# A change to a kernel

A Trainium2 kernel in raw Bass. Each change is traced through the code before it is run; then its result is given, and at the end why.

## The inputs

The reference program's inputs, by name, type and shape:

~~~text
x: float32 [2, 192, 64, 64]
L0_conv_w_qkv: float32 [576, 192]
L0_conv_b_qkv: float32 [576]
L0_conv_w_dw: float32 [576, 1, 3, 3]
L0_conv_b_dw: float32 [576]
L0_conv_w_proj: float32 [192, 192]
L0_conv_b_proj: float32 [192]
L0_conv_temperature: float32 [4, 1, 1]
L1_conv_ln_w: float32 [192]
L1_conv_ln_b: float32 [192]
L1_conv_Wq: float32 [192, 192]
L1_conv_Wk: float32 [192, 192]
L1_conv_Wv: float32 [192, 192]
L1_conv_w1: float32 [1]
L1_conv_w2: float32 [1]
~~~

## The kernel

This version passes the check below. Parts that the changes do not touch are left out, as marked.

~~~python
from contextlib import ExitStack
import concourse.bass as bass
from concourse import mybir
F32 = mybir.dt.float32
F16 = mybir.dt.float16
F32R = mybir.dt.float32r
ALU = mybir.AluOpType
ACT = mybir.ActivationFunctionType
AX_X = mybir.AxisListType.X
B, C, HH, WW = 2, 192, 64, 64
N = HH * WW
HEADS, HD = 4, 48
CT, CP = 2, 96
P = 128
HALF = 64
KR = HALF + HD
CH = 512
NCH = N // CH
KT = N // P
NB = 1024
NBL = N // NB
# ... lines 22 to 24 left out
SPLIT = 256.0
# ... lines 26 to 49 left out
def layer0(nc, x, z_dram, w_qkv, vecs, temperature, consts, ss_dram, rn_dram, den_dram, o_dram):
    with ExitStack() as ctx:
        def sb(name, shape, dt=F32, scope=None):
            return (scope or ctx).enter_context(nc.sbuf_tensor(name, shape, dt))
        def psum(name, shape):
            return ctx.enter_context(nc.psum_tensor(name, shape, F32))
        def sem(name):
            return ctx.enter_context(nc.semaphore(name))
# ... lines 58 to 69 left out
        mhalf = sb("mhalf", [P, 2, KT])
# ... lines 71 to 112 left out
        ps_s = psum("ps_s", [P, 2, NB])
# ... lines 114 to 125 left out
        powed = sem("powed")
# ... lines 127 to 167 left out
        FAR = 5
        NCONST = 3
        with nc.Block() as block:
            @block.sync
            def _(sp):
# ... lines 173 to 179 left out
                sp.dma_start(temp[:, :], temperature.partition_broadcast(P)).then_inc(const_in, 16)
# ... lines 181 to 192 left out
                def denominators(g, j):
                    at = NBL * g + j
                    sp.wait_ge(acc_free, at + 3)
                    sp.dma_start(den_dram[bass.ds(g, 1), j * NB:(j + 1) * NB].rearrange("o (h n) -> (o h) n", h=2),
                                 acc_s[HD::HALF, :]).then_inc(den_out, 16)
                    sp.wait_ge(den_out, 16 * (at + 1))
# ... lines 199 to 202 left out
                def store_block(g, j):
# ... lines 204 to 208 left out
                    sp.sem_inc(o_stored, 1)
# ... lines 210 to 217 left out
                def norms_out(k):
# ... lines 219 to 221 left out
                    for h in range(2):
                        sp.dma_start(sq[h * HALF:h * HALF + HD, :],
                                     rn_dram[h:h + 1, :].partition_broadcast(HD)).then_inc(rn_in, 16)
# ... lines 225 to 247 left out
                sp.sem_inc(o_stored, 2)
                sp.sem_inc(rn_in, 32)
# ... lines 250 to 270 left out
                for c in range(4):
                    cols = slice(c * NB, (c + 1) * NB)
                    for h in range(2):
                        sp.dma_start(sq[h * HALF:h * HALF + HD, cols],
                                     rn_dram[h:h + 1, cols].partition_broadcast(HD)).then_inc(rn_first[c], 16)
# ... lines 276 to 326 left out
            def _(pool):
# ... lines 328 to 334 left out
                pool.memset(mhalf[:, :, :], -0.5).then_inc(zero_set, 1)
# ... lines 336 to 338 left out
                def prepare(k, convs):
# ... lines 340 to 344 left out
                    pool.tensor_tensor(nry[:, :, :], nrm[:, :, :], mhalf[:, :, :], ALU.pow).then_inc(powed, 1)
                    for c in range(4):
                        pool.wait_ge(unit_op, 8 * k + 2 * c + 2)
                        pool.tensor_tensor(lo[:, c % 2, :], u[:, :], hi[:, c % 2, :], ALU.subtract).then_inc(lo_done, 1)
                pool.wait_ge(gn_powed, 1)
                pool.wait_ge(gn_pow_asked, 1)
                pool.tensor_tensor(gy[:, :], var[:, :], half_g[:, :], ALU.pow).then_inc(gn_powed, 1)
                pool.wait_ge(zero_set, 3)
                pool.wait_ge(root_asked, 1)
                pool.tensor_tensor(root[:, :], root[:, :], half_t[:, :], ALU.pow).then_inc(rooted, 1)
                pool.wait_ge(gn1_op, 6)
                pool.tensor_tensor(gy1[:, :], var1[:, :], half_g[:, :], ALU.pow).then_inc(gn1_pow, 1)
# ... lines 357 to 361 left out
                pool.tensor_scalar(gt1[:, :], gt1[:, :], -0.5, 1.5, ALU.mult, ALU.add).then_inc(gn1_pow, 1)
# ... lines 363 to 372 left out
            def _(act):
                def head(slot, g):
                    act.wait_ge(cur_set, g + 1)
                    for a in range(STEPS):
# ... lines 377 to 379 left out
                        act.activation(prob[:, a % PR, :], ps_s[:, a % 2, :], ACT.Exp,
                                       bias=cur[:, slot:slot + 1], scale=1.0 / SPLIT).then_inc(exped, 1)
                def evac_project(slot, c, conv_needed):
# ... lines 383 to 388 left out
                    act.activation(pad[:, rows, 1:WW + 1], ps_h[0:KR, n % 2, :].rearrange("p (r c) -> p r c", c=WW),
                                   ACT.Identity, bias=vec[0:KR, slot, 0:1]).then_inc(help_free, 1)
# ... lines 391 to 394 left out
                def evac_sums(q):
                    n = 8 if q == 0 else 14
                    act.wait_ge(help_full, n + 1)
                    act.activation(ss[:, q, :], ps_h[:, n % 2, :], ACT.Copy).then_inc(help_free, 1)
                def high(c):
# ... lines 400 to 402 left out
                    act.activation(hi[:, c % 2, :], u[:, :], ACT.Copy).then_inc(unit_op, 1)
                def evac_far(c):
                    at = c - FAR
                    act.wait_ge(far_full, at + 1)
                    act.activation(vv[:, c * CH:(c + 1) * CH], ps_s[0:KR, at // 2, at % 2 * CH:(at % 2 + 1) * CH],
                                   ACT.Identity, bias=vec[0:KR, 1, 10:11]).then_inc(far_out, 1)
                act.sem_inc(exped, 2)
                act.wait_ge(gn_op, 10)
                for h in range(2):
                    cols = slice(h * N // 2, (h + 1) * N // 2)
                    act.activation(xin[:, 1, cols], xin[:, 1, cols], ACT.Identity,
                                   bias=shift[:, 1:2], scale=gy[:, 1:2]).then_inc(z_high, 1)
# ... lines 415 to 420 left out
                for tap in range(TAPS):
                    act.activation(diag[:, tap, :], ident[0:KR, 0:KR], ACT.Copy,
                                   scale=vec[0:KR, 1, 1 + tap:2 + tap]).then_inc(diag_set, 1)
# ... lines 424 to 430 left out
                act.activation(away1[:, :], ps_a[0:CP, 1, 0:CT], ACT.Copy, scale=-1.0 / N).then_inc(gn1_op, 1)
# ... lines 432 to 437 left out
                act.activation(var1[:, :], ps_a[0:CP, 1, 8:8 + CT], ACT.Identity, bias=tiny[:, 0:1],
                               scale=1.0 / N).then_inc(gn1_op, 1)
# ... lines 440 to 446 left out
                for t in range(CT):
                    act.activation(shift1[:, t:t + 1], away1[:, t:t + 1], ACT.Copy, scale=gy1[:, t:t + 1]).then_inc(gn1_op, 1)
                act.wait_ge(gn1_op, 8)
                for t in range(CT):
                    act.activation(xin[:, CT + t, :], xin[:, CT + t, :], ACT.Identity,
                                   bias=shift1[:, t:t + 1], scale=gy1[:, t:t + 1]).then_inc(z1_made, 1)
# ... lines 453 to 460 left out
                act.activation(nry[:, :, :], nrm[:, :, :], ACT.Sqrt).then_inc(powed, 1)
# ... lines 462 to 474 left out
            def _(pe):
# ... lines 476 to 531 left out
                for c in range(FAR, 8):
                    at = c - FAR
# ... lines 534 to 622 left out
            def _(dve):
                def full(n):
                    dve.wait_ge(help_full, n + 1)
                def evac_project(slot, c, use):
# ... lines 627 to 629 left out
                    dve.tensor_scalar(pad[:, rows, 1:WW + 1], ps_h[0:KR, bank, :].rearrange("p (r c) -> p r c", c=WW),
                                      vec[0:KR, slot, 0:1], None, ALU.add).then_inc(help_free, 1)
# ... lines 632 to 656 left out
                def norms(k):
                    dve.wait_ge(norm_asked, k + 1)
                    dve.wait_ge(powed, k + 1)
# ... lines 660 to 665 left out
                    dve.scalar_tensor_tensor(out=nry[:, :, :], in0=nrt[:, :, :], scalar=1.5, in1=nry[:, :, :],
                                             op0=ALU.add, op1=ALU.mult).then_inc(norm_op, 1)
# ... lines 668 to 694 left out
                def copy_acc(g, j):
                    dve.wait_ge(pv_done, STEPS * g + KT * (j + 1))
                    dve.wait_ge(o_op, NBL * g + j + 1)
                    dve.tensor_copy(acc_s[:, :], ps_a[:, j % 2, :]).then_inc(acc_free, 1)
                def finish(g, j):
                    at = NBL * g + j
                    dve.wait_ge(acc_free, at + 3)
                    dve.wait_ge(den_in, 32 * (at + 1))
                    dve.reciprocal(rden[:, :], rden[:, :]).then_inc(den_over, 1)
                    dve.wait_ge(den_over, at + 1)
                    dve.wait_ge(o_stored, at + 1)
                    dve.tensor_tensor(o_s[:, j % 2, :], acc_s[:, :], rden[:, :], ALU.mult).then_inc(o_op, 1)
                dve.sem_inc(acc_free, 2)
                dve.sem_inc(o_op, 1)
# ... lines 709 to 728 left out
                dve.tensor_tensor(var[:, :], mv[:, :, 1], dev[:, :], ALU.add).then_inc(gn_asked, 1)
                dve.wait_ge(gn_full, 2)
                dve.wait_ge(gn_asked, 2)
                dve.tensor_scalar(var[:, :], ps_a[0:CP, 0, 8:8 + CT], 1e-5, None, ALU.add).then_inc(gn_pow_asked, 1)
# ... lines 733 to 739 left out
                for h in range(2):
                    cols = slice(h * N // 2, (h + 1) * N // 2)
                    dve.tensor_scalar(xin[:, 0, cols], xin[:, 0, cols], mean[:, 0:1], gy[:, 0:1],
                                      ALU.subtract, ALU.mult).then_inc(z_low, 1)
# ... lines 744 to 749 left out
                dve.tensor_scalar(tabs[:, :], tabs[:, :], -1.0, SAFE, ALU.mult, ALU.add).then_inc(vstep, 1)
# ... lines 751 to 781 left out
                def low(c):
                    dve.wait_ge(unit_op, 2 * c + 2)
                    dve.tensor_tensor(lo[:, c % 2, :], u[:, :], hi[:, c % 2, :], ALU.subtract).then_inc(lo_done, 1)
# ... lines 785 to 790 left out
                dve.wait_ge(powed, 1)
# ... lines 792 to 875 left out
def layer1(nc, x, o_dram, weights, consts, m_dram, r_dram, res_dram, q_dram, out):
    with ExitStack() as ctx:
        def sb(name, shape, dt=F32, scope=None):
            return (scope or ctx).enter_context(nc.sbuf_tensor(name, shape, dt))
        def psum(name, shape):
            return ctx.enter_context(nc.psum_tensor(name, shape, F32))
        def sem(name):
            return ctx.enter_context(nc.semaphore(name))
        QB = 1024
        NQ = N // QB
# ... lines 886 to 892 stand in the diff
        RT = 2 * C // P
        QT = 4
# ... lines 895 to 898 left out
        vb = sb("vb", [P, N])
        rn = sb("rn", [P, N])
        sqr = [vb, rn]
        v_hl = sb("v_hl", [P, KT, 2 * C], F16)
# ... lines 903 to 907 left out
        pvec = sb("pvec", [CP, CT, 3])
# ... lines 909 to 912 left out
        meanm = sb("meanm", [CP, CP])
        ident = sb("ident1", [P, P])
        stats = sb("stats", [CP, CT, NCH, 6])
# ... lines 916 to 924 stand in the diff
        sums = sb("sums", [P, 2, NQ])
        fac = sb("fac", [P, 2, NQ])
# ... lines 927 to 942 left out
        with ExitStack() as first:
            xg = sb("xg", [CP, CT, N], F32, first)
            o_buf = sb("o_buf", [CP, 4, CT, CH], F32, first)
            x_buf = sb("x_buf", [CP, 4, CT, CH], F32, first)
# ... lines 947 to 952 stand in the diff
        at_lo = sb("at_lo", [P, 2, KT, P], F16)
        p_hi = sb("p_hi", [P, N], F16)
# ... lines 955 to 958 left out
        ps_s = psum("ps_s1", [P, 2, QB])
        ps_t = psum("ps_t1", [P, 2, CH])
        ps_o = psum("ps_o1", [P, 2 * CH])
        const_in = sem("const_in1")
        chunk_in = [sem(f"chunk_in{i}") for i in range(4)]
        s_full = sem("s_full")
        s_free = sem("s_free")
# ... lines 966 to 968 left out
        wqk_set = sem("wqk_set")
        pow_asked = sem("pow_asked1")
        powed = sem("powed1")
        g_ready = sem("g_ready")
        g_made = sem("g_made")
        xg_made = sem("xg_made")
# ... lines 975 to 985 stand in the diff
        k_in = [sem(f"k_in{i}") for i in range(2)]
        ph_made = sem("ph_made")
# ... lines 988 to 1007 left out
        ob_made = sem("ob_made")
        res_in = [sem(f"res_in{i}") for i in range(2)]
# ... lines 1010 to 1016 stand in the diff
            def _(sp):
                for dst, src in ((wp, weights["wp"]), (wq, weights["wq"]), (wk, weights["wk"]), (wv, weights["wv"])):
                    sp.dma_start(dst[:, :, :], src).then_inc(const_in, 16)
                sp.dma_start(pvec[:, :, :], weights["pvec"]).then_inc(const_in, 16)
                sp.dma_start(mixw[:, :], weights["mix"].partition_broadcast(P)).then_inc(const_in, 16)
                sp.dma_start(group[:, :], consts["group"]).then_inc(const_in, 16)
                sp.dma_start(meanm[:, :], consts["mean"]).then_inc(const_in, 16)
                sp.dma_start(ident[:, :], consts["ident"]).then_inc(const_in, 16)
                def image(b):
                    if b:
                        sp.wait_ge(w_done, NG * RB * b)
                    for c in range(NCH):
                        s = c % 4
                        if c >= 4:
                            sp.wait_ge(stat, (STAT + NCH) * b + c - 3)
                        cols = slice(c * CH, (c + 1) * CH)
                        for buf, src in ((o_buf, o_dram[b]), (x_buf, x[b])):
                            sp.dma_start(buf[:, s, :, :],
                                         src[:, cols].rearrange("(t p) n -> p t n", p=CP)).then_inc(chunk_in[s], 16)
                    for c in range(NCH):
# ... lines 1037 to 1050 stand in the diff
                        s = c % 2
                        sp.wait_ge(xh_made, NCH * b + c + 1)
                        for tile, to, part, t, frm, n in ((0, 0, 0, 0, 0, 96), (0, 96, 0, 1, 0, 32), (1, 0, 0, 1, 32, 64),
# ... lines 1054 to 1056 left out
                            sp.dma_start(kst[to:to + n, tile, cols], xs[frm:frm + n, s, part, t, :]).then_inc(k_in[s], 16)
                    def store_q(c):
                        cols = slice(c * CH, (c + 1) * CH)
# ... lines 1060 to 1075 left out
                    def load_q(row, s):
                        sp.wait_ge(s_full, b * USE + PRO + NQ * (row - 1))
# ... lines 1078 to 1088 left out
                    def turn_chunk(row, s, c, first=False):
                        cols = slice(c * QB, (c + 1) * QB)
# ... lines 1091 to 1117 left out
                        sp.wait_ge(ot_out[s], 16 * RB // 2 * (b + 1))
                for b in range(B):
                    image(b)
# ... lines 1121 to 1139 stand in the diff
                                           xs[:, c % 2, 0, :, :], ALU.subtract).then_inc(xl_made, 1)
                    def high(row, s, c):
                        if not 0 <= row < RB:
                            return
                        cols = slice(c * QB, (c + 1) * QB)
# ... lines 1145 to 1148 left out
                    def low(row, s, c):
                        if not 0 <= row < RB:
                            return
                        cols = slice(c * QB, (c + 1) * QB)
                        pool.wait_ge(hi_made[c], RB * b + row + 1)
                        pool.tensor_tensor(p_lo[:, cols], prob[s][:, cols], p_hi[:, cols], ALU.subtract).then_inc(lo_made[c], 1)
# ... lines 1155 to 1162 left out
                        slot(t, t % 2)
            @block.scalar
            def _(act):
# ... lines 1166 to 1198 stand in the diff
                        return b or not isinstance(row, int) or row >= n
                    def relu(row, s, c):
                        if not live(row):
                            return
                        cols = slice(c * QB, (c + 1) * QB)
# ... lines 1204 to 1206 left out
                        act.activation(sqr[s][:, cols], neg[:, c, :], ACT.Relu, scale=-1.0).then_inc(relued[c], 1)
                    def square(row, s, c):
                        if not live(row):
                            return
                        cols = slice(c * QB, (c + 1) * QB)
                        act.wait_ge(mx_op, MX * (RB * b + row) + MX)
                        act.wait_ge(relued[c], RB * b + row + 1)
                        act.activation(sqr[s][:, cols], sqr[s][:, cols], ACT.Square, scale=inv[:, s:s + 1]).then_inc(squared[c], 1)
                    def exp_piece(row, s, c):
# ... lines 1216 to 1220 left out
                        act.activation(prob[s][:, c * QB:(c + 1) * QB], neg[:, c, :], ACT.Exp,
                                       bias=nbias[:, s, c:c + 1], scale=-1.0,
                                       accum_out=sums[:, s, c:c + 1]).then_inc(exped[c], 1)
                    def factors(row, s):
# ... lines 1225 to 1227 left out
                        act.activation(fac[:, s, :], nbias[:, s, :], ACT.Exp,
                                       bias=nbmin[:, s:s + 1], scale=-1.0).then_inc(fac_made, 1)
                    def high(row, s, c):
# ... lines 1231 to 1236 left out
                        act.activation(p_hi[:, cols], prob[s][:, cols], ACT.Copy).then_inc(hi_made[c], 1)
# ... lines 1238 to 1263 left out
            def _(pe):
# ... lines 1265 to 1270 left out
                for b in range(B):
                    n = [0]
                    def pair_free():
                        n[0] += 1
                        pe.wait_ge(s_free, b * PRO + n[0])
                        return (n[0] - 1) % 2
                    if b:
                        pe.wait_ge(s_taken, NQ * RB * b)
                    for c in range(NCH):
                        s = c % 4
                        pe.wait_ge(chunk_in[s], 32 * (2 * b + c // 4 + 1))
                        i = pair_free()
                        for o in range(CT):
                            for t in range(CT):
                                ins = pe.matmul(ps_s[0:CP, i, o * CH:(o + 1) * CH], wp[:, t, o * CP:(o + 1) * CP],
                                                o_buf[:, s, t, :], start=(t == 0), stop=(t == CT - 1))
                        ins.then_inc(s_full, 1)
                    if not b:
                        pe.wait_ge(reach_op, REACH)
                        for t in range(CT):
                            pe.matmul(ps_t[0:CP, 0, 0:C], meanm[:, :], g[:, t, 0:C], start=(t == 0), stop=(t == CT - 1))
                        for o in range(CT):
                            for t in range(CT):
                                ins = pe.matmul(ps_t[0:CP, 1, o * 8:o * 8 + 2], g[:, t, o * CP:(o + 1) * CP], meanm[:, 0:2],
# ... lines 1295 to 1299 left out
                                            start=True, stop=True)
                        ins.then_inc(reach_full, 1)
# ... lines 1302 to 1324 stand in the diff
                                ins = pe.matmul(ps_s[0:CP, i, o * CH:(o + 1) * CH], wqk[:, t, o * CP:(o + 1) * CP],
                                                g[:, t, c * CH:(c + 1) * CH], start=(t == 0), stop=(t == CT - 1))
                        ins.then_inc(s_full, 1)
                        i = pair_free()
                        for m in range(4):
                            for t in range(CT):
# ... lines 1331 to 1336 stand in the diff
                            pe.wait_ge(qs_in[s], 16 * (RB // 2 * b + j + 1))
                        if h == 0:
                            if first and c < 2:
                                pe.wait_ge(s_free, b * PRO + 2 + PRO)
                            else:
                                pe.wait_ge(s_taken, NQ * (RB * b + row) + c - 1)
                        cols = slice(u * CH, (u + 1) * CH)
                        terms = [(0, 0), (2, 0), (1, 1), (3, 1), (0, 2)]
                        for t, (qt, ktile) in enumerate(terms):
                            ins = pe.matmul(ps_s[:, c % 2, h * CH:(h + 1) * CH], qs[:, s, qt, :], kst[:, ktile, cols],
                                            start=(t == 0), stop=(t == len(terms) - 1))
                        if h == 1:
                            ins.then_inc(s_full, 1)
                    def weigh_group(row, s, u, first=False):
# ... lines 1351 to 1354 left out
                        for m in range(GR):
                            kt = u * GR + m
                            for t, (a, wide) in enumerate(((at_hi, 2 * C), (at_lo, C))):
                                ins = pe.matmul(ps_o[:, s * CH:s * CH + wide], a[:, s, kt, :], v_hl[:, kt, 0:wide],
                                                start=(kt == 0 and t == 0), stop=(kt == KT - 1 and t == 1))
# ... lines 1360 to 1391 left out
            def _(dve):
                dve.sem_inc(s_free, 2)
# ... lines 1394 to 1403 left out
                dve.tensor_scalar(mix[:, 5:6], mix[:, 5:6], 1e-30, None, ALU.max).then_inc(pow_asked, 1)
                dve.wait_ge(pow_asked, 1)
                dve.wait_ge(powed, 2)
# ... lines 1407 to 1411 left out
                dve.tensor_scalar(wqk[:, :, :], ps_o[0:CP, 0:CT * C].rearrange("p (t c) -> p t c", t=CT), mix[0:CP, 7:8], None,
# ... lines 1413 to 1419 left out
                reach_step(dve.scalar_tensor_tensor(out=reach[:, :, 0:2], in0=pvec[:, :, 1:3], scalar=-1.0, in1=pvec[:, :, 1:3],
                                                    op0=ALU.mult, op1=ALU.max))
                reach_step(dve.scalar_tensor_tensor(out=reach[:, :, 2:3], in0=reach[:, :, 0:1], scalar=FARTHEST,
                                                    in1=reach[:, :, 1:2], op0=ALU.mult, op1=ALU.add))
# ... lines 1424 to 1429 left out
                def fit_weights():
                    dve.wait_ge(reach_full, 1)
                    dve.tensor_scalar(lift[:, :, 0:1], reach[:, :, 2:3], 1e-30, 1.0 / SPAN, ALU.max, ALU.mult)
                    dve.tensor_copy(rrow[:, :], ps_t[:, 1, HALF:HALF + C])
                    reach_step(dve.tensor_scalar(scale_v[:, :], ps_t[0:CP, 0, 0:C], 1e-30, C / SPAN, ALU.max, ALU.mult))
                    dve.reciprocal(lift[:, :, 1:2], lift[:, :, 0:1])
                    dve.reciprocal(scale_v[:, :], scale_v[:, :])
                    reach_step(dve.tensor_tensor(krow[:, :], rrow[:, :], ps_t[:, 0, C:2 * C], ALU.mult))
                    reach_step(dve.tensor_reduce(top[:, 0:1], krow[:, :], AX_X, ALU.max))
                    reach_step(dve.tensor_scalar(top[:, 1:2], top[:, 0:1], 1e-30, 1.0 / SPAN, ALU.max, ALU.mult))
                    dve.reciprocal(top[:, 2:3], top[:, 1:2])
                    reach_step(dve.tensor_scalar(mtmp[:, 0:1], mix[:, 7:8], -GAIN, None, ALU.mult))
                    reach_step(dve.reciprocal(top[:, 3:4], mtmp[:, 0:1]))
                    dve.scalar_tensor_tensor(out=mix[:, 6:7], in0=mix[:, 6:7], scalar=-1.0 / SPAN, in1=top[:, 1:2],
                                             op0=ALU.mult, op1=ALU.mult)
# ... lines 1445 to 1450 stand in the diff
                        dve.scalar_tensor_tensor(out=wv[:, t, :], in0=wv[:, t, :], scalar=lift[:, t, 0:1], in1=scale_v[:, :],
                                                 op0=ALU.mult, op1=ALU.mult)
                        ins = dve.tensor_scalar(unscale[:, t:t + 1], ps_t[0:CP, 1, t * 8:t * 8 + 1], 1e-30, C / SPAN,
                                                ALU.max, ALU.mult)
                    ins.then_inc(wqk_set, 1)
                    dve.wait_ge(wqk_set, 1)
                for b in range(B):
                    n = [0]
                    st = [(STAT + NCH) * b]
                    def full():
                        n[0] += 1
                        dve.wait_ge(s_full, b * USE + n[0])
                        return (n[0] - 1) % 2
# ... lines 1464 to 1467 left out
                    for c in range(NCH):
                        s = c % 4
                        cols = slice(c * CH, (c + 1) * CH)
                        i = full()
                        for t in range(CT):
                            ins = dve.scalar_tensor_tensor(out=xg[:, t, cols], in0=ps_s[0:CP, i, t * CH:(t + 1) * CH],
                                                           scalar=pvec[:, t, 0:1], in1=x_buf[:, s, t, :],
                                                           op0=ALU.add, op1=ALU.add)
                        ins.then_inc(s_free, 1)
                        dve.wait_ge(s_free, b * PRO + 2 + n[0])
                        for t in range(CT):
                            ins = dve.bn_stats(stats[:, t, c, :], xg[:, t, cols])
# ... lines 1480 to 1483 left out
                    stat_step(dve.tensor_copy(gst[:, 0, :], mv[:, :, 0]))
                    dve.wait_ge(f_full, 1 + FUSE * b + 1)
                    stat_step(dve.tensor_tensor(gst[:, 1, :], gst[:, 0, :], ps_o[0:CP, 0:CT], ALU.subtract))
                    stat_step(dve.tensor_copy(gst[:, 0, :], ps_o[0:CP, 0:CT]))
                    stat_step(dve.tensor_tensor(gst[:, 1, :], gst[:, 1, :], gst[:, 1, :], ALU.mult))
# ... lines 1489 to 1557 stand in the diff
                        if not live(row):
                            return
                        at = MX * (RB * b + row)
                        dve.wait_ge(s_full, b * USE + PRO + NQ * row + c + 1)
                        if b or not isinstance(row, int) or row:
                            dve.wait_ge(exped[c], RB * b + row)
                        dve.tensor_scalar(neg[:, c, :], ps_s[:, c % 2, :], mix[:, 6:7], None, ALU.mult, ALU.min,
                                          accum_out=nbias[:, s, c:c + 1]).then_inc(mx_op, 1)
                        dve.wait_ge(mx_op, at + c + 1)
                        dve.sem_inc(s_taken, 1)
                        if c == NQ - 1:
                            dve.tensor_reduce(nbmin[:, s:s + 1], nbias[:, s, :], AX_X, ALU.min).then_inc(mx_op, 1)
                            dve.wait_ge(mx_op, at + NQ + 1)
                            dve.tensor_scalar(m1[:, s:s + 1], nbmin[:, s:s + 1], 1.0 / GAIN, top[:, 3:4], ALU.mult, ALU.min).then_inc(mx_op, 1)
                            dve.wait_ge(mx_op, at + NQ + 2)
                            dve.reciprocal(inv[:, s:s + 1], m1[:, s:s + 1]).then_inc(mx_op, 1)
                    def coefficients(row, s):
                        if not live(row):
                            return
                        at = CO * (RB * b + row)
# ... lines 1578 to 1582 left out
                        dve.wait_ge(c_op, at + 1)
                        dve.scalar_tensor_tensor(out=part[:, :], in0=fac[:, s, :], scalar=back[:, s:s + 1], in1=sums[:, s, :],
                                                 op0=ALU.mult, op1=ALU.mult, accum_out=total[:, :]).then_inc(c_op, 1)
                        dve.wait_ge(c_op, at + 2)
                        dve.reciprocal(total[:, :], total[:, :]).then_inc(c_op, 1)
                        dve.wait_ge(c_op, at + 3)
                        dve.tensor_scalar(coef[:, s, :], fac[:, s, :], total[:, 0:1], mix[:, 4:5], ALU.mult, ALU.mult).then_inc(c_op, 1)
                        dve.wait_ge(c_op, at + 4)
                    def combine(row, s, c):
# ... lines 1592 to 1595 left out
                        dve.scalar_tensor_tensor(out=prob[s][:, cols], in0=prob[s][:, cols], scalar=coef[:, s, c:c + 1],
                                                 in1=sqr[s][:, cols], op0=ALU.mult, op1=ALU.add).then_inc(p_made[c], 1)
                    def copy_output(row, s):
# ... lines 1599 to 1604 left out
                        dve.scalar_tensor_tensor(out=ob[:, :], in0=ps_o[:, s * CH:s * CH + C], scalar=back[:, s:s + 1],
                                                 in1=ob_lo[:, :], op0=ALU.mult, op1=ALU.add).then_inc(ob_made, 1)
# ... lines 1607 to 1638 left out
def build(nc, a, out):
# ... lines 1640 to 1645 left out
    m_dram = nc.dram_tensor("m_scratch", [1, N], F32, kind="Internal").ap()
    r_dram = nc.dram_tensor("r_scratch", [1, N], F32, kind="Internal").ap()
# ... lines 1648 to 1701 left out
~~~

## The check

Each version is built for the chip and then run in the instruction-level simulator with its race detector on. The run must end, and the outputs must be finite and agree with the reference within bounds. A version can fail by a data race, a semaphore race, a deadlock, NaN or inf, wrong values, a read of memory that it has not written, or a refusal by the build. The simulator fills memory that was never written with NaN and refuses most reads of bytes that still belong to an earlier tile. The race detector takes semaphore waits and drains, with what follows from them, as order. Queue order serves between TensorE's matmuls and transposes, except in the row-tile case below; on another engine it does not order a compute instruction's write after an earlier compute instruction's read, whatever the distance. It also counts as data races, when nothing orders them, two engines on one PSUM bank and 32-partition quadrant, reads included; two matmuls from different row tiles of one tiling mode into one bank and quadrant; and two Pool instructions in which different Q7 cores both read or both write the same 16 partitions, the cores being counted from each operand's start partition. A wait on an engine's compute instruction covers its earlier compute instructions. Most reads of SBUF or PSUM bytes last written under another tensor's name are refused, padding included.

## Change 1, to the kernel above

~~~diff
--- before.py
+++ after.py
@@ -886,7 +886,7 @@
         RB = KT
         GR = 4
         NG = KT // GR
-        PRO = 8 * 3 + 16
+        PRO = NCH + 2 * NCH
         USE = PRO + RB * NQ
         MX, CO = NQ + 3, 4
         KC = KT // NQ
@@ -916,9 +916,7 @@
         mv = sb("mv", [CP, CT, 2])
         gst = sb("gst", [CP, 5, CT])
         mhalf = sb("mhalf1", [P, KT])
-        tv = sb("tv", [P, KT])
-        ty = sb("ty", [P, KT])
-        tt = sb("tt", [P, KT])
+        eps2 = sb("eps2", [CP, 1])
         neg = sb("neg", [P, NQ, QB])
         nbias = sb("nbias", [P, 2, NQ])
         nbmin = sb("nbmin", [P, 2])
@@ -947,6 +945,7 @@
             sq_buf = sb("sq_buf", [CP, 2, CT, CH], F32, first)
         kst = sb("kst", [P, RT, N], F16)
         with ExitStack() as second:
+            below_xs = sb("below_xs", [CP, CT, 2 * CH], F32, second)
             xs = sb("xs", [CP, 2, 2, CT, CH], F16, second)
             qst = sb("qst", [CP, 2, 2, CT, CH], F16, second)
         at_hi = sb("at_hi", [P, 2, KT, P], F16)
@@ -975,11 +974,11 @@
         res_out = sem("res_out")
         dev_made = sem("dev_made")
         sq_made = sem("sq_made1")
-        v_out = sem("v_out")
-        v_in = sem("v_in")
-        tok = sem("tok")
-        r_out = sem("r_out")
-        r_in = sem("r_in")
+        mean_full = sem("mean_full")
+        var_full = sem("var_full")
+        root_made = sem("root_made")
+        root_op = sem("root_op")
+        x_done = sem("x_done")
         ln_op = sem("ln_op")
         xh_made = sem("xh_made")
         xl_made = sem("xl_made")
@@ -1010,7 +1009,7 @@
         ot_made = sem("ot_made")
         ot_out = [sem(f"ot_out{i}") for i in range(2)]
         NCONST = 9
-        STAT, TOK, LN = 8, 4, 4 * NCH
+        STAT = 8
         FUSE = 2
         with nc.Block() as block:
             @block.sync
@@ -1037,14 +1036,6 @@
                         sp.wait_ge(xg_made, NCH * b + c + 1)
                         cols = slice(c * CH, (c + 1) * CH)
                         sp.dma_start(res_dram[b, :, cols].rearrange("(t p) n -> p t n", p=CP), xg[:, :, cols]).then_inc(res_out, 16)
-                    sp.wait_ge(s_free, b * PRO + 2 + 24)
-                    sp.dma_start(m_dram, vb[0:1, :]).then_inc(v_out, 16)
-                    sp.wait_ge(v_out, 16 * b + 16)
-                    sp.dma_start(tv[:, :], m_dram.rearrange("o (p t) -> (o p) t", p=P)).then_inc(v_in, 16)
-                    sp.wait_ge(tok, TOK * b + 4)
-                    sp.dma_start(r_dram.rearrange("o (p t) -> (o p) t", p=P), ty[:, :]).then_inc(r_out, 16)
-                    sp.wait_ge(r_out, 16 * b + 16)
-                    sp.dma_start(rn[0:CP, :], r_dram.partition_broadcast(CP)).then_inc(r_in, 16)
                     sp.wait_ge(res_out, 16 * NCH * (b + 1))
                     def place_k(c):
                         cols = slice(c * CH, (c + 1) * CH)
@@ -1121,19 +1112,18 @@
             @block.gpsimd
             def _(pool):
                 pool.memset(spread[:, :], 1.0)
+                pool.memset(eps2[:, :], 2e-5)
                 pool.memset(mhalf[:, :], -0.5).then_inc(powed, 1)
                 pool.wait_ge(powed, 1)
                 pool.wait_ge(pow_asked, 1)
                 pool.tensor_tensor(mix[:, 6:7], mix[:, 5:6], mhalf[:, 0:1], ALU.pow).then_inc(powed, 1)
                 for b in range(B):
-                    pool.wait_ge(pow_asked, 2 * b + 2)
+                    pool.wait_ge(pow_asked, b + 2)
                     pool.tensor_tensor(gst[:, 3, :], gst[:, 2, :], mhalf[0:CP, 0:CT], ALU.pow).then_inc(powed, 1)
-                    pool.wait_ge(g_made, CT * b + CT)
                     for c in range(NCH):
+                        pool.wait_ge(g_made, 2 * CT * b + CT * (1 + c // 4))
                         cols = slice(c * CH, (c + 1) * CH)
                         pool.tensor_tensor(xg[:, :, cols], xg[:, :, cols], g[:, :, cols], ALU.add).then_inc(xg_made, 1)
-                    pool.wait_ge(pow_asked, 2 * b + 3)
-                    pool.tensor_tensor(ty[:, :], tv[:, :], mhalf[:, :], ALU.pow).then_inc(powed, 1)
                     for c in range(NCH):
                         pool.wait_ge(xh_made, NCH * b + c + 1)
                         pool.tensor_tensor(xs[:, c % 2, 1, :, :], g[:, :, c * CH:(c + 1) * CH],
@@ -1166,33 +1156,50 @@
                 act.wait_ge(const_in, 16 * NCONST)
                 act.activation(mix[:, 0:2], mixw[:, :], ACT.Exp).then_inc(mix_exp, 1)
                 for b in range(B):
-                    for c in range(NCH):
+                    def square_dev(c):
                         act.wait_ge(dev_made, NCH * b + c + 1)
                         if c >= 2:
-                            act.wait_ge(s_full, b * USE + 16 + c - 1)
+                            act.wait_ge(var_full, NCH * b + c - 1)
                         act.activation(sq_buf[:, c % 2, :, :], g[:, :, c * CH:(c + 1) * CH], ACT.Square).then_inc(sq_made, 1)
+                    def first_root(c):
+                        cols = slice(c * CH, (c + 1) * CH)
+                        act.wait_ge(var_full, NCH * b + c + 1)
+                        act.activation(rn[0:CP, cols], ps_o[0:CP, CH:2 * CH], ACT.Ln, bias=eps2[:, 0:1],
+                                       scale=2.0).then_inc(root_made, 1)
+                        act.wait_ge(root_made, 2 * (NCH * b + c) + 1)
+                        act.activation(rn[0:CP, cols], rn[0:CP, cols], ACT.Exp, scale=-0.5).then_inc(root_made, 1)
                     def high_x(c):
-                        act.wait_ge(ln_op, LN * b + 4 * c + 4)
+                        cols = slice(c * CH, (c + 1) * CH)
+                        for t in range(CT):
+                            act.wait_ge(ln_op, CT * (NCH * b + c) + t + 1)
+                            act.activation(g[:, t, cols], g[:, t, cols], ACT.Identity, bias=pvec[:, t, 2:3]).then_inc(x_done, 1)
+                        act.wait_ge(x_done, CT * (NCH * b + c) + CT)
                         if c >= 2:
                             act.wait_ge(k_in[c % 2], 6 * 16 * (NCH // 2 * b + c // 2))
-                        act.activation(xs[:, c % 2, 0, :, :], g[:, :, c * CH:(c + 1) * CH], ACT.Copy).then_inc(xh_made, 1)
-                    def high_qv(c):
-                        u = 24 + 2 * c
+                        act.activation(xs[:, c % 2, 0, :, :], g[:, :, cols], ACT.Copy).then_inc(xh_made, 1)
+                    def high_q(c):
+                        u = NCH + 2 * c
                         act.wait_ge(s_full, b * USE + u + 1)
                         if c >= 2:
                             act.wait_ge(q_out[c % 2], 4 * 16 * (NCH // 2 * b + c // 2))
                         act.activation(qst[:, c % 2, 0, :, :], ps_s[0:CP, u % 2, :].rearrange("p (t n) -> p t n", t=CT),
                                        ACT.Copy).then_inc(ph_made, 1)
-                        u += 1
+                    def high_v(c):
+                        u = NCH + 2 * c + 1
                         act.wait_ge(s_full, b * USE + u + 1)
                         act.activation(v_hl[:, 4 * c:4 * c + 4, 0:C], ps_s[:, u % 2, :].rearrange("p (m d) -> p m d", m=4)[:, :, 0:C],
                                        ACT.Copy).then_inc(ph_made, 1)
-                    for c in range(NCH):
-                        high_x(c)
-                        if c >= 2:
-                            high_qv(c - 2)
-                    high_qv(NCH - 2)
-                    high_qv(NCH - 1)
+                    for i in range(NCH + 3):
+                        if i >= 3:
+                            high_v(i - 3)
+                        if i < NCH:
+                            square_dev(i)
+                        if 1 <= i <= NCH:
+                            first_root(i - 1)
+                        if 2 <= i <= NCH + 1:
+                            high_q(i - 2)
+                        if 1 <= i <= NCH:
+                            high_x(i - 1)
                     def live(row):
                         return not isinstance(row, int) or 0 <= row < RB
                     def past(row, n):
@@ -1302,23 +1309,24 @@
                     for j, src in enumerate((0, 2)):
                         pe.wait_ge(stat, (STAT + NCH) * b + NCH + (2 if j == 0 else 6))
                         pe.matmul(ps_o[0:CP, j * 8:j * 8 + CT], group[:, :], gst[:, src, :], start=True, stop=True).then_inc(f_full, 1)
-                    pe.wait_ge(g_made, CT * b + CT)
-                    for c in range(NCH):
-                        i = pair_free()
+                    def mean_of(c):
+                        pe.wait_ge(g_made, 2 * CT * b + CT * (1 + c // 4))
+                        if c:
+                            pe.wait_ge(dev_made, NCH * b + c)
                         for t in range(CT):
-                            ins = pe.matmul(ps_s[0:CP, i, 0:CH], meanm[:, :], g[:, t, c * CH:(c + 1) * CH],
+                            ins = pe.matmul(ps_o[0:CP, 0:CH], meanm[:, :], g[:, t, c * CH:(c + 1) * CH],
                                             start=(t == 0), stop=(t == CT - 1))
-                        ins.then_inc(s_full, 1)
-                    for c in range(NCH):
+                        ins.then_inc(mean_full, 1)
+                    def variance_of(c):
                         pe.wait_ge(sq_made, NCH * b + c + 1)
-                        i = pair_free()
+                        if c:
+                            pe.wait_ge(root_op, 3 * (NCH * b + c - 1) + 1)
                         for t in range(CT):
-                            ins = pe.matmul(ps_s[0:CP, i, 0:CH], meanm[:, :], sq_buf[:, c % 2, t, :],
+                            ins = pe.matmul(ps_o[0:CP, CH:2 * CH], meanm[:, :], sq_buf[:, c % 2, t, :],
                                             start=(t == 0), stop=(t == CT - 1))
-                        ins.then_inc(s_full, 1)
-                    pe.wait_ge(wqk_set, 1)
-                    for c in range(NCH):
-                        pe.wait_ge(ln_op, LN * b + 4 * c + 4)
+                        ins.then_inc(var_full, 1)
+                    def q_and_v(c):
+                        pe.wait_ge(x_done, CT * (NCH * b + c) + CT)
                         i = pair_free()
                         for o in range(CT):
                             for t in range(CT):
@@ -1331,6 +1339,15 @@
                                 ins = pe.matmul(ps_s[:, i, m * 256:m * 256 + C], g[:, t, (4 * c + m) * P:(4 * c + m + 1) * P],
                                                 wv[:, t, :], start=(t == 0), stop=(t == CT - 1))
                         ins.then_inc(s_full, 1)
+                    for i in range(NCH + 2):
+                        if i < NCH:
+                            mean_of(i)
+                        if 1 <= i <= NCH:
+                            variance_of(i - 1)
+                        if i == 2:
+                            pe.wait_ge(wqk_set, 1)
+                        if i >= 2:
+                            q_and_v(i - 2)
                     def score_half(row, s, j, u, first=False):
                         c, h = u // 2, u % 2
                         if u == 0:
@@ -1445,6 +1462,7 @@
                     for t in range(CT):
                         dve.tensor_scalar(pvec[:, t, 1:3], pvec[:, t, 1:3], lift[:, t, 1:2], None, ALU.mult)
                     reach_step(dve.tensor_scalar(rrow[:, :], rrow[:, :], top[:, 2:3], None, ALU.mult))
+                    dve.tensor_scalar(pvec[:, :, 1:2], pvec[:, :, 1:2], -(2.0 ** 0.5), None, ALU.mult)
                     for t in range(CT):
                         dve.scalar_tensor_tensor(out=wqk[:, t, :], in0=wqk[:, t, :], scalar=lift[:, t, 0:1], in1=rrow[0:CP, :],
                                                  op0=ALU.mult, op1=ALU.mult)
@@ -1489,69 +1507,69 @@
                     stat_step(dve.tensor_tensor(gst[:, 2, :], gst[:, 1, :], mv[:, :, 1], ALU.add))
                     dve.wait_ge(f_full, 1 + FUSE * b + 2)
                     dve.tensor_scalar(gst[:, 2, :], ps_o[0:CP, 8:8 + CT], 1e-5, None, ALU.add).then_inc(pow_asked, 1)
-                    dve.wait_ge(pow_asked, 2 * b + 2)
-                    dve.wait_ge(powed, 2 * b + 3)
+                    dve.wait_ge(pow_asked, b + 2)
+                    dve.wait_ge(powed, b + 3)
                     stat_step(dve.scalar_tensor_tensor(out=gst[:, 4, :], in0=gst[:, 2, :], scalar=-0.5, in1=gst[:, 3, :],
                                                        op0=ALU.mult, op1=ALU.mult))
                     stat_step(dve.tensor_tensor(gst[:, 4, :], gst[:, 4, :], gst[:, 3, :], ALU.mult))
                     dve.scalar_tensor_tensor(out=gst[:, 3, :], in0=gst[:, 4, :], scalar=1.5, in1=gst[:, 3, :],
                                              op0=ALU.add, op1=ALU.mult).then_inc(g_ready, 1)
                     dve.wait_ge(g_ready, b + 1)
-                    for t in range(CT):
-                        dve.tensor_scalar(g[:, t, :], xg[:, t, :], gst[:, 0, t:t + 1], gst[:, 3, t:t + 1],
-                                          ALU.subtract, ALU.mult).then_inc(g_made, 1)
-                    dve.wait_ge(g_made, CT * b + CT)
-                    for c in range(NCH):
+                    for h in range(2):
+                        cols = slice(h * N // 2, (h + 1) * N // 2)
+                        for t in range(CT):
+                            dve.tensor_scalar(g[:, t, cols], xg[:, t, cols], gst[:, 0, t:t + 1], gst[:, 3, t:t + 1],
+                                              ALU.subtract, ALU.mult).then_inc(g_made, 1)
+                    def deviate(c):
                         cols = slice(c * CH, (c + 1) * CH)
-                        i = full()
+                        dve.wait_ge(mean_full, NCH * b + c + 1)
+                        dve.wait_ge(g_made, 2 * CT * b + CT * (1 + c // 4))
                         dve.wait_ge(xg_made, NCH * b + c + 1)
                         for t in range(CT):
-                            ins = dve.tensor_tensor(g[:, t, cols], g[:, t, cols], ps_s[0:CP, i, 0:CH], ALU.subtract)
+                            ins = dve.tensor_tensor(g[:, t, cols], g[:, t, cols], ps_o[0:CP, 0:CH], ALU.subtract)
                         ins.then_inc(dev_made, 1)
+                    def second_root(c):
+                        cols = slice(c * CH, (c + 1) * CH)
+                        at = 3 * (NCH * b + c)
+                        dve.wait_ge(root_made, 2 * (NCH * b + c) + 2)
+                        dve.scalar_tensor_tensor(out=vb[0:CP, cols], in0=ps_o[0:CP, CH:2 * CH], scalar=1e-5, in1=rn[0:CP, cols],
+                                                 op0=ALU.add, op1=ALU.mult).then_inc(root_op, 1)
+                        dve.wait_ge(root_op, at + 1)
+                        dve.tensor_tensor(vb[0:CP, cols], vb[0:CP, cols], rn[0:CP, cols], ALU.mult).then_inc(root_op, 1)
+                        dve.wait_ge(root_op, at + 2)
+                        dve.scalar_tensor_tensor(out=rn[0:CP, cols], in0=vb[0:CP, cols], scalar=-1.5, in1=rn[0:CP, cols],
+                                                 op0=ALU.add, op1=ALU.mult).then_inc(root_op, 1)
+                        dve.wait_ge(root_op, at + 3)
+                    def scale_x(c):
+                        cols = slice(c * CH, (c + 1) * CH)
                         dve.wait_ge(dev_made, NCH * b + c + 1)
-                        dve.sem_inc(s_free, 1)
-                    for c in range(NCH):
-                        i = full()
-                        dve.tensor_copy(vb[0:CP, c * CH:(c + 1) * CH], ps_s[0:CP, i, 0:CH]).then_inc(s_free, 1)
-                    if not b:
-                        fit_weights()
-                    dve.wait_ge(v_in, 16 * b + 16)
-                    if b:
-                        dve.wait_ge(r_out, 16 * b)
-                    dve.tensor_scalar(tv[:, :], tv[:, :], 1e-5, None, ALU.add).then_inc(pow_asked, 1)
-                    dve.wait_ge(pow_asked, 2 * b + 3)
-                    dve.wait_ge(powed, 2 * b + 4)
-                    dve.scalar_tensor_tensor(out=tt[:, :], in0=tv[:, :], scalar=-0.5, in1=ty[:, :],
-                                             op0=ALU.mult, op1=ALU.mult).then_inc(tok, 1)
-                    dve.wait_ge(tok, TOK * b + 1)
-                    dve.tensor_tensor(tt[:, :], tt[:, :], ty[:, :], ALU.mult).then_inc(tok, 1)
-                    dve.wait_ge(tok, TOK * b + 2)
-                    dve.scalar_tensor_tensor(out=ty[:, :], in0=tt[:, :], scalar=1.5, in1=ty[:, :],
-                                             op0=ALU.add, op1=ALU.mult).then_inc(tok, 2)
-                    dve.wait_ge(r_in, 16 * b + 16)
-                    def low_qv(c):
+                        for t in range(CT):
+                            dve.scalar_tensor_tensor(out=g[:, t, cols], in0=g[:, t, cols], scalar=pvec[:, t, 1:2],
+                                                     in1=rn[0:CP, cols], op0=ALU.mult, op1=ALU.mult).then_inc(ln_op, 1)
+                    def low_q(c):
                         i = full()
                         dve.wait_ge(ph_made, 2 * (NCH * b + c) + 1)
                         dve.tensor_tensor(qst[:, c % 2, 1, :, :], ps_s[0:CP, i, :].rearrange("p (t n) -> p t n", t=CT),
                                           qst[:, c % 2, 0, :, :], ALU.subtract).then_inc(ql_made, 1)
                         dve.wait_ge(ql_made, NCH * b + c + 1)
                         dve.sem_inc(s_free, 1)
+                    def low_v(c):
                         i = full()
                         dve.wait_ge(ph_made, 2 * (NCH * b + c) + 2)
                         dve.tensor_tensor(v_hl[:, 4 * c:4 * c + 4, C:2 * C], ps_s[:, i, :].rearrange("p (m d) -> p m d", m=4)[:, :, 0:C],
                                           v_hl[:, 4 * c:4 * c + 4, 0:C], ALU.subtract).then_inc(s_free, 1)
-                    for c in range(NCH):
-                        cols = slice(c * CH, (c + 1) * CH)
-                        for t in range(CT):
-                            dve.scalar_tensor_tensor(out=g[:, t, cols], in0=g[:, t, cols], scalar=pvec[:, t, 1:2],
-                                                     in1=rn[0:CP, cols], op0=ALU.mult, op1=ALU.mult).then_inc(ln_op, 1)
-                        for t in range(CT):
-                            dve.wait_ge(ln_op, LN * b + 4 * c + 1 + t)
-                            dve.tensor_scalar(g[:, t, cols], g[:, t, cols], pvec[:, t, 2:3], None, ALU.add).then_inc(ln_op, 1)
-                        if c >= 2:
-                            low_qv(c - 2)
-                    low_qv(NCH - 2)
-                    low_qv(NCH - 1)
+                    for i in range(NCH + 3):
+                        if i >= 3:
+                            low_v(i - 3)
+                        if i < NCH:
+                            deviate(i)
+                        if i == 0 and not b:
+                            fit_weights()
+                        if 1 <= i <= NCH:
+                            second_root(i - 1)
+                            scale_x(i - 1)
+                        if 2 <= i <= NCH + 1:
+                            low_q(i - 2)
                     def live(row):
                         return not isinstance(row, int) or 0 <= row < RB
                     def maximum(row, s, c):
~~~

### Trace

1. The diff in order.
- `PRO = NCH + 2 * NCH` = 24 replaces 40. `USE` follows it.
- SBUF: `tv`, `ty`, `tt` go; `eps2` [96, 1] comes. `below_xs` is placed under `xs` and `qst`.
- Five semaphores go; `mean_full`, `var_full`, `root_made`, `root_op`, `x_done` come. `TOK` and `LN` go.
- SP: the variance trip through `m_dram`/`r_dram` goes.
- Pool: `eps2` memset added, second pow dropped, waits renumbered, `g_made` waited per half.
- ACT: staggered loop; `first_root` (Ln, Exp) on `rn`, `high_x` adds the bias to `g`.
- PE: means go to `ps_o` bank 0, variances to bank 1; loop staggered.
- DVE: `pvec` column 1 times -sqrt 2; `g` made in halves; `deviate`, `second_root`, `scale_x`, `low_q`, `low_v` staggered.

2. Space and aliases. In `first`, relative to its start: `xg` 0..32768, `o_buf` ..49152, `x_buf` ..65536, `sq_buf` ..73728. Then `kst` is 3*4096*2 = 24576 bytes, `below_xs` 24576..32768, `xs` ..40960, `qst` ..49152. Does `xs`, now written earlier, hit a live `xg`? No: both `xs` and `qst` lie in `o_buf`. PE finished reading `o_buf` before the `s_full` that DVE consumed to build `xg`, and ACT's `ln_op` wait descends from that. `sq_buf` is disjoint from both. `kst` does overlap `xg`, but SP keeps `sp.wait_ge(res_out, 16 * NCH * (b + 1))` before `place_k`; the stores follow `xg_made`, and that follows `g_made` for the DVE reads. `at_hi` keeps its address, and the peak does not grow.

3. Does `at_lo` (40960..57344) now overwrite a `qst` still being stored? Formerly `at_hi` covered `qst`. Both are fed by transposes of finished rows. The lines that wait on the last `q_out` are left out, so this cannot be closed fully; the printed lines show no break.

4. Pool counts. `powed`: memset 1, mix pow 2, image 0 gives 3, image 1 gives 4; DVE waits `b + 3`. `pow_asked`: 1 from mix, then `b + 2` on both sides. `eps2` is written before the `mhalf` memset on Pool. ACT reads it after `var_full`, from `sq_made`, from `dev_made`, which DVE issues after `xg_made`, a later Pool instruction. Ordered.

5. `g` in halves. `g_made` rises 2 per half, 4 per image. Chunk 3 needs 4b+2, chunk 4 needs 4b+4; 2048 columns are four chunks. Pool writes `xg` chunks 0 to 3 while DVE reads columns 2048 on for h=1: disjoint. `deviate(c)` overwrites `g` after `mean_full` (PE read) and `xg_made` (Pool read).

6. Bank 0 of `ps_o`. DVE's last read of the group sums, `ps_o[0:CP, 8:8 + CT]`, precedes `g_made`, which `mean_of(0)` waits for. `mean_of(c)` waits `dev_made` 8b+c, so `deviate(c-1)` has read. At b=1 the old output copies are earlier DVE instructions than that `g_made`.

7. Bank 1. Readers of chunk c are ACT's Ln and DVE's first `second_root` operation. DVE waits `root_made` 2k+2, so the two reads do not overlap. `variance_of(c)` waits `root_op` 3(k-1)+1, so the DVE read, and with it the ACT read, is over. ACT's next Ln waits for that variance. The Trainium skill's PSUM page makes even read against read on one bank and quadrant an error; here each pair has a wait. The weighing matmuls follow PE's wait for `x_done` of chunk 7, which descends from `scale_x(7)`.

8. `g` after the deviation. Does `scale_x(c)` race the ACT Square? `root_made` follows `var_full`, which follows `sq_made`. Is ACT's in-place Identity ordered after its own Square read? Yes, by its `ln_op` wait through the same chain. `ln_op` waits are 2k+1 and 2k+2; `x_done` at 2k+2 covers both halves before Copy and PE. Pool waits `xh_made`. `square_dev(c)` reuses `sq_buf` after `var_full` 8b+c-1, chunk c-2.

9. `rn` and `vb`. Exp waits `root_made` 2k+1. DVE waits after each of its three operations, so no bare write-after-read remains. Columns are disjoint between chunks. At b=1 ACT's write to `rn` follows DVE's reads of `sqr` through `dev_made`.

10. Arithmetic. Ln(2v + 2e-5), Exp of -0.5 of it: y = 1/sqrt(2w), w = v + 1e-5. Then `vb` = w*y*y and `rn` = (w*y*y - 1.5)*y, the Newton step for 1/sqrt(2w) with sign flipped. Column 1 of `pvec` carries -sqrt 2, so the product is +1/sqrt(w). The sign and factor close. Is the rescale ordered after the `lift` multiply? The `reach_step` on `rrow` lies between; its body is left out, but the neighbouring dependent calls rely on it waiting. The rescale adds no `reach_op`, runs once, and precedes `wqk_set`, whose wait covers it before `scale_x(0)`. `reach` was taken from `pvec` earlier.

11. Pair counts. The input phase uses pairs 1 to 8, then q0, v0, q1, v1 ... use 9 to 24. ACT takes q at u = 8+2c (slot 0) and v at slot 1. DVE runs low_q(0) at i=2, low_v(0) then low_q(1) at i=3, ending with low_v(7) at i=10. ACT has the same order, so `ph_made` 2k+1 is q and 2k+2 is v. `s_free` totals 2 + 24 per image, as `first` in `score_half` expects.

12. Deadlock. Trip 0: mean 0, deviate 0, weights, square 0. Trip 1: mean 1 (dev 1), variance 0, deviate 1, Ln/Exp 0, root and scale 0, `high_x(0)`. Trip 2: mean 2, variance 1 (`root_op` 1), q0 and v0 (`x_done` 2), then `high_q(0)`, `low_q(0)`. Trip 3: variance 2 needs `root_op` 4, done; q1 needs `s_free` 11 from `low_q(0)`; v1 needs 12 from `low_v(0)`, first in DVE's trip, fed by `high_v(0)`, first in ACT's. `deviate(3)` needs mean 3, issued before q1. A middle trip repeats this. Trip 9 does v6, q7; trip 10 v7.

13. Can SP close a cycle? `high_x(c)` waits for `place_k(c-2)`, and `high_q(c)` for `store_q(c-2)`. The calling loop is left out. The old ACT order, x(c) then q(c-2), suggests that SP needs no more than `high_x(c)` before that store; now `high_x(c)` sits at trip c+1, before `high_q(c)` at trip c+2. Residual stores need only `xg_made`, which Pool makes before any `xh_made`. No cycle shows.

14. Legality. Each new DVE instruction has at most one PSUM tensor input; Pool touches only SBUF; each matmul output is 512 fp32, one bank. Ln and Exp have a set in common, so at worst table loads cost time.

15. Weighing. No fault is found. The riskiest new access is the variance matmul rewriting bank 1 after two engines read it; `pe.wait_ge(root_op, 3 * (NCH * b + c - 1) + 1)` closes it. What remains is the unseen SP loop, the unseen `q_out` waits and accuracy, which the Newton step restores. The forecast is that the version passes.

Verdict before the run: it passes the check (chance of passing: 86 in 100).

### Result

The version passed the check. It also gave the right result on a Trainium2 chip.

## Why change 1 passed

A near version failed with a data race:

~~~text
RaceCondition: Single-core race (core 0)
WRITE(xs) without proper synchronization with prior op READ(xg) that updates res_out to 80, but this WRITE only waited on res_out >= 0. The prior op is SDMA packets on HWDGE queue of SP (qSPDynamicHW) engines 0,1,2,3,4,5,6,7,8,9,10,11,12,13,14,15 (#839 on engine 0).
Prior Instruction I-10861 :  SP DMACopy wait:S[xg_made]>=5 out=[dt.float32@res_scratch_set+2048:[[4096, 96], [393216, 2], [1, 512]]] in=[dt.float32@xg_set+2048:[[8192, 96], [4096, 2], [1, 512]]] queue=qSPDynamicHW mode=Copy oob_is_err=True cce_op=AluOpType.bypass single_packet=False ant_dge_precooked=True  update:S[res_out]+=16
[cut]
~~~

From that version to this one:

~~~diff
--- before.py
+++ after.py
@@ -946,4 +946,5 @@
         kst = sb("kst", [P, RT, N], F16)
         with ExitStack() as second:
+            below_xs = sb("below_xs", [CP, CT, 2 * CH], F32, second)
             xs = sb("xs", [CP, 2, 2, CT, CH], F16, second)
             qst = sb("qst", [CP, 2, 2, CT, CH], F16, second)
~~~

The most fragile place is where `xs` lies. `xg` fills bytes 0 to 32768 of the `first` region and `kst` covers 0 to 24576 of the same bytes. Without the pad, `xs` starts at 24576, which is `xg[:, 1, 2048:4096]`, the second channel tile of chunks 4 to 7. `below_xs` is 8192 bytes and moves `xs` to 32768, into the finished `o_buf`.

The pad matters because the first `high_x` can now run early. `deviate(0)` needs only `xg_made` at 1, and for chunks 0 and 1 ACT's Copy into `xs` waits on `x_done` alone, with no wait that follows from `res_out`. Only SP waits for the residual stores before `place_k`.

The near version differs by this one line. Its message names WRITE(xs) against the read of `xg` by the store that waits `S[xg_made]>=5` and brings `res_out` to 80, chunk 4, while the write had waited on `res_out >= 0`. That read starts at element 2048 of `xg`, and its second run, 4096 elements further on at element 6144 (byte 24576), is where the overlap begins.

In the kernel before the change, `xs` lay there too, but `ln_op` came after `r_in`, the completion of a load issued behind all the stores on SP's queue. That probably protected it: the Trainium skill's DMA page says that within one queue of one SDMA engine a later completion implies that earlier reads are finished. The deciding address rule comes from the code, the overlap from the message.

The trace in hindsight. The forecast was right. Step 2 decided it: it placed `xs` at 32768 to 40960, clear of `xg`, and closed the `o_buf` reuse through `s_full` and `ln_op`.

Step 13 is false in "which Pool makes before any `xh_made`". ACT increments `xh_made`, and its first increment needs only `xg_made` at 2 of 8. Pool makes all eight before its own first wait on `xh_made`, which is enough for the absence of a cycle. The false words hide that ACT's first write to `xs` can come before Pool has made all eight; the near version failed on the missing order between such a write and the store's read.

Step 3 (`at_lo` over `qst`) and step 13 (SP's calling loop) rested on left-out lines, and step 10 on the body of `reach_step`. The pass settles these for the checker; the chip run shows a right result.

To carry over. When a change lets a buffer be written earlier, work out its byte range against the scope it reuses, and check that the write waits for every DMA still reading those bytes or that the ranges are disjoint. A removed DMA round trip may have supplied that wait.
